# A change to a kernel

A Trainium2 kernel in raw Bass. Each change is traced through the code before it is run; then its result is given, and at the end why.

## The inputs

From the reference program:

~~~python
kernel_name = 'mk_seq_postln_d1_jaxref_r4_934021'
_drawn_inputs = setup_inputs
def setup_inputs(seed: int=0):
    np.random.seed(seed)
    _w = jnp.asarray
    def _L0_attn_setup():
        import jax, jax.numpy as jnp
        import numpy as np
        B, T, D_MODEL = (2, 256, 256)
        H, DEPTH = (8, 5)
        DH = D_MODEL // H
        key = jax.random.key(seed)
        k_x, k_wp, k_bp, k_wv, k_wo = jax.random.split(key, 5)
        x = jax.random.normal(k_x, (B, T, D_MODEL), dtype=jnp.float32)
        Wp = jax.random.normal(k_wp, (D_MODEL, H * DEPTH), dtype=jnp.float32) * 0.02
        bp = jnp.zeros((H * DEPTH,), dtype=jnp.float32)
        Wv = jax.random.normal(k_wv, (D_MODEL, D_MODEL), dtype=jnp.float32) * 0.02
        Wo = jax.random.normal(k_wo, (D_MODEL, D_MODEL), dtype=jnp.float32) * 0.02
        return {'x': x, 'Wp': Wp, 'bp': bp, 'Wv': Wv, 'Wo': Wo}
    _L0_attn_in = _L0_attn_setup()
    def _L0_ffn_setup():
        import jax, jax.numpy as jnp
        import numpy as np
        DIM = 256
        HIDDEN = 768
        SCALE = 1.0 / 127.0
        def _dequant(w_int, dtype):
            return w_int.astype(dtype) * jnp.asarray(SCALE, dtype)
        key = jax.random.key(seed)
        k_x, k_g, k_u, k_d = jax.random.split(key, 4)
        x = jax.random.normal(k_x, (4, 512, DIM), dtype=jnp.float32)
        w_gate = jax.random.randint(k_g, (HIDDEN, DIM), -127, 128, dtype=jnp.int32)
        w_up = jax.random.randint(k_u, (HIDDEN, DIM), -127, 128, dtype=jnp.int32)
        w_down = jax.random.randint(k_d, (DIM, HIDDEN), -127, 128, dtype=jnp.int32)
        return {'x': x, 'w_gate': w_gate, 'w_up': w_up, 'w_down': w_down}
    _L0_ffn_in = _L0_ffn_setup()
    _d = {'L0_attn_x': _L0_attn_in['x'], 'L0_attn_Wp': _L0_attn_in['Wp'], 'L0_attn_bp': _L0_attn_in['bp'], 'L0_attn_Wv': _L0_attn_in['Wv'], 'L0_attn_Wo': _L0_attn_in['Wo'], 'L0_ffn_w_gate': _L0_ffn_in['w_gate'], 'L0_ffn_w_up': _L0_ffn_in['w_up'], 'L0_ffn_w_down': _L0_ffn_in['w_down']}
    _x0 = _d['L0_attn_x']
    _d['L0_attn_x'] = jax.random.normal(jax.random.fold_in(jax.random.key(seed), 1), (8, 1024, 256), dtype=_x0.dtype)
    del _x0
    return _d
def setup_inputs(seed=0):
    import zlib
    import numpy as np
    out = dict(_drawn_inputs(seed))
    spreads = {'L0_attn_bp': (0.0, 0.8)}
    factors = {'L0_attn_Wp': 8.0, 'L0_attn_Wv': 4.439, 'L0_attn_Wo': 4.431}
    for name, (base, spread) in spreads.items():
        noise = np.random.default_rng([zlib.crc32(name.encode()), seed]).standard_normal(out[name].shape)
        drawn = base * np.exp(spread * noise) if base else spread * noise
        out[name] = jnp.asarray(drawn.astype(out[name].dtype))
    for name, factor in factors.items():
        out[name] = (out[name] * factor).astype(out[name].dtype)
    return out
~~~

## The kernel

This version passes the check below. Parts that the changes do not touch are left out, as marked.

~~~python
from contextlib import ExitStack
import concourse.bass as bass
from concourse import mybir
P = 128
ALU = mybir.AluOpType
ACT = mybir.ActivationFunctionType
AX = mybir.AxisListType
F32 = mybir.dt.float32
F16 = mybir.dt.float16
BF16 = mybir.dt.bfloat16
I32 = mybir.dt.int32
RMAX = bass.bass_isa.ReduceOp.max
DEPTH = 5
NF = 2 ** DEPTH
QUANT = 1.0 / 127.0
EPS = 1e-5
CH = 512
P_SLOTS = 3
HSLOTS = 3
LAG = 2
def seq_postln_kernel(nc, x, xT, Wp, bp, Wv, Wo, wgT, wuT, wdT, out):
    B, T, D = x.shape
    H = Wp.shape[1] // DEPTH
    DH = D // H
    F = wgT.shape[1]
    NT = T // P
    KD = D // P
    NG = H // 4
    NC = T // CH
    TC = CH // P
    M1 = F // P
    HD = H * DEPTH
    HT = NT // 2
    VZ = D + HD
    assert DH == 32 and NF == 32 and KD == 2 and NG == 2 and NC == 2 and M1 == 6 and NT == 8
    CHUNKS = [(c, g) for c in range(NC) for g in range(NG)]
    STEPS = [(q, c, g, j) for q, (c, g) in enumerate(CHUNKS) for j in range(TC * (c + 1))]
    NS = len(STEPS)
    NQ = len(CHUNKS)
    DIAG = [i for i, (q, c, g, j) in enumerate(STEPS) if j >= TC * c]
    LAST = {q: max(i for i, s in enumerate(STEPS) if s[0] == q) for q in range(NQ)}
    GROUP_END = {g: max(i for i, s in enumerate(STEPS) if s[2] == g) + 1 for g in range(NG)}
    GATES = NC * M1
    STACK_DMAS = 4 * 2
    def gate_pair(d, n):
        return [("gate", d, n), ("tanh", d, n), ("up", d, n), ("hidden", d, n)]
    def halves(d, n):
        return [("hid_hi", d, n), ("hid_lo", d, n)]
    def turn_x1(d, c):
        return [(kind, d, c, k) for k in range(KD) for kind in ("turn_x1", "split_x1")]
    def turn_f(d, g, c):
        return [("turn_f", d, g, c), ("phi", d, g, c)]
    def vz(d, *tiles):
        return [(kind, d, t) for t in tiles for kind in ("vz", "vz_out")]
    def project(d, c):
        return [(kind, d, c, s) for s in range(2) for kind in ("project", "residual")]
    def down(d, c, s):
        return [("down", d, c, s), ("ffn_residual", d, c, s)]
    def norm(ln, d, c):
        return [("stats", ln, d, c), ("rsqrt", ln, d, c)]
    BETWEEN = {
# ... lines 62 to 87 left out
    BATCH_AT = {"stats": 2, "rsqrt": 2, "apply": 2}
    def between(b, i):
        found = []
        for what, *n in BETWEEN[i]:
            at = BATCH_AT.get(what, 1) - 1
            n[at] += b
            if 0 <= n[at] < B and (what not in ("load_x", "load_xT") or n[at] > 0):
                found += [(what, *n)]
        return found
    def first_projections():
        plan = [("scale",)]
        for h in range(2):
            plan += vz(0, *range(HT * h, HT * (h + 1))) + [("bias", 0, h), ("squash", 0, h), ("features", 0, h)]
        for c in range(NC):
            for g in range(NG):
                plan += turn_f(0, g, c)
        plan += [("phi_store", 0, 0), ("stack", 0, 0), ("phi_store", 0, 1), ("load_xT", 1)]
        return plan
    def attention(s):
        b, i = divmod(s, NS)
        plan = []
        if b < B:
            plan += [("scores", b, i), ("exps", b, i)]
            if i in DIAG:
                plan += [("mask", b, i)]
            if s == 0:
                plan += [("weights",)]
        plan += between(b, i)
        if LAG <= s < B * NS + LAG:
            b, i = divmod(s - LAG, NS)
            plan += [("weigh", b, i)] + [("normalise", b, q) for q in range(NQ) if LAST[q] == i]
        return plan
    SLOTS_ALL = (B + 1) * NS
    PLAN = first_projections()
    for s in range(SLOTS_ALL):
        PLAN += attention(s)
    FIRST_GATE = min(n for n, e in enumerate(PLAN) if e[0] == "gate")
    MISC, misc_uses = {}, [0, 0]
    for what, *n in PLAN:
        if what in ("scale", "vz", "turn_f", "project", "turn_x1", "gate", "up", "down"):
            k = len(MISC) % 2
            MISC[(what, *n)] = (k, misc_uses[k])
            misc_uses[k] += 1
    NORM = {tuple(n): at for at, n in enumerate([n for what, *n in PLAN if what == "stats"])}
    with ExitStack() as ctx:
        def sb(name, shape, dt):
            return ctx.enter_context(nc.sbuf_tensor(name, shape, dt))
        def sem(name):
            return ctx.enter_context(nc.semaphore(name))
        xT_sb = sb("xT_sb", [P, KD, T], F32)
        x_sb = sb("x_sb", [P, NT, D], F32)
        vz_sb = sb("vz_sb", [P, 2, NT, VZ], F32)
        z_sb = sb("z_sb", [P, NT, HD], F32)
# ... lines 141 to 155 left out
        WN = KD * F
        HB = M1 * CH // 2
# ... lines 158 to 163 left out
        w_int = [work[:, n * WN:(n + 1) * WN].bitcast(I32) for n in range(3)]
        w_rest = work[:, 3 * WN:4 * WN]
        wvp_sb = sb("wvp_sb", [P, KD, VZ], F32)
        bp_sb = sb("bp_sb", [P, HD], F32)
        wo_sb = sb("wo_sb", [P, KD, D], F32)
        w_parts = sb("w_parts", [P, 3, 3, WN], BF16)
# ... lines 170 to 178 left out
        w_max = sb("w_max", [P, 4], F32)
        w_gmax = sb("w_gmax", [P, 4], F32)
        rest_max = sb("rest_max", [P, 3], F32)
# ... lines 182 to 187 left out
        slot = [ctx.enter_context(nc.psum_tensor(f"slot{n}", [P, 2, CH], F32)) for n in range(2)]
        ctx_ps = ctx.enter_context(nc.psum_tensor("ctx_ps", [P, CH], F32))
        den_ps = ctx.enter_context(nc.psum_tensor("den_ps", [P, CH], F32))
        misc = [ctx.enter_context(nc.psum_tensor(f"misc{n}", [P, CH], F32)) for n in range(2)]
        xT_in = sem("xT_in")
        x_in = sem("x_in")
        weights_in = sem("weights_in")
        ints_in = sem("ints_in")
        wo_in = sem("wo_in")
        phi_stored = [sem(f"phi{g}_stored") for g in range(NG)]
        stacks_in = [sem(f"stacks{g}_in") for g in range(NG)]
# ... lines 199 to 202 left out
        misc_filled = [sem(f"misc{n}_filled") for n in range(2)]
        misc_drained = [sem(f"misc{n}_drained") for n in range(2)]
        slot_filled = [sem(f"slot{n}_filled") for n in range(2)]
        slot_drained = [sem(f"slot{n}_drained") for n in range(2)]
        z_ready = sem("z_ready")
        u_ready = sem("u_ready")
        feat_ready = sem("feat_ready")
        phi_hi_ready = sem("phi_hi_ready")
# ... lines 211 to 227 left out
        split_step = sem("split_step")
        w_max_ready = sem("w_max_ready")
# ... lines 230 to 232 left out
        phi_dram = nc.dram_tensor("phi_dram", (2, H * NF, T), F16, kind="Internal").ap()
        x_v = x.rearrange("b (t p) d -> b p t d", p=P)
        xT_v = xT.rearrange("b (k p) t -> b p k t", p=P)
# ... lines 236 to 238 left out
        def _(sp):
            def load_xT(b):
                k, n = MISC["vz", b - 1, NT - 1]
                sp.wait_ge(misc_filled[k], n + 1)
                sp.dma_start(xT_sb[:, :, :], xT_v[b, :, :, :]).then_inc(xT_in, 16)
            def load_x(b):
                k, n = MISC["project", b - 1, 1, 1]
                sp.wait_ge(misc_drained[k], n + 1)
                sp.dma_start(x_sb[:, :, :], x_v[b, :, :, :]).then_inc(x_in, 16)
            def phi_store(b, g):
                for c in range(NC):
                    k, n = MISC["turn_f", b, g, c]
                    sp.wait_ge(misc_drained[k], n + 1)
                if b >= 1:
                    sp.wait_ge(stacks_in[g], 16 * STACK_DMAS * b)
                for r, part in enumerate((phi_hi, phi_lo)):
                    sp.dma_start(phi_dram[r, g * P:(g + 1) * P, :], part[:, g, :]).then_inc(phi_stored[g], 16)
            def stack(b, g):
                if b >= 1:
                    sp.wait_ge(slot_filled[1], NS * (b - 1) + GROUP_END[g])
                sp.wait_ge(phi_stored[g], 16 * 2 * (b + 1))
                for q in range(4):
                    for dest, r in ((key_stack, q // 2), (query_stack, q % 2)):
                        sp.dma_start(dest[32 * q:32 * q + 32, 4 * g:4 * g + 4, :],
                                     phi_dram[r, g * P:(g + 1) * P, :].rearrange("(h p) n -> p h n", p=NF))\
                            .then_inc(stacks_in[g], 16)
            def store(b, c):
                sp.wait_ge(ln_done, TC * (NORM[1, b, c] + 1))
                sp.dma_start(out_v[b, :, TC * c:TC * (c + 1), :],
                             x1[:, TC * c:TC * (c + 1), :]).then_inc(out_stored[c], 16)
            sp.dma_start(xT_sb[:, :, :], xT_v[0, :, :, :]).then_inc(xT_in, 16)
            sp.dma_start(wvp_sb[:, :, 0:D], Wv.rearrange("(k p) n -> p k n", p=P)).then_inc(weights_in, 16)
            sp.dma_start(wvp_sb[:, :, D:VZ], Wp.rearrange("(k p) n -> p k n", p=P)).then_inc(weights_in, 16)
            sp.dma_start(bp_sb[:, :], bp.rearrange("(a n) -> a n", a=1).partition_broadcast(P)).then_inc(weights_in, 16)
            for n, w in enumerate((wgT, wuT)):
                sp.dma_start(w_int[n].rearrange("p (k n) -> p k n", k=KD),
                             w.rearrange("(k p) n -> p k n", p=P)).then_inc(ints_in, 16)
            sp.dma_start(w_int[2].rearrange("p (m n) -> p m n", m=M1),
                         wdT.rearrange("(m p) n -> p m n", p=P)).then_inc(ints_in, 16)
            sp.dma_start(wo_sb[:, :, :], Wo.rearrange("(k p) n -> p k n", p=P)).then_inc(wo_in, 16)
            sp.dma_start(x_sb[:, :, :], x_v[0, :, :, :]).then_inc(x_in, 16)
            for what, *n in PLAN:
                if what == "load_xT":
                    load_xT(*n)
                elif what == "load_x":
                    load_x(*n)
                elif what == "phi_store":
                    phi_store(*n)
                elif what == "stack":
                    stack(*n)
                elif what == "store":
                    store(*n)
            for c in range(NC):
                sp.wait_ge(out_stored[c], 16 * B)
        @block.gpsimd
        def _(pool):
            pool.memset(ident[:, :], 0.0).then_inc(ident_ready, 1)
            pool.memset(neg_half[:, :], -0.5).then_inc(consts_ready, 1)
            pool.memset(ones[:, :], 1.0).then_inc(consts_ready, 1)
            pool.wait_ge(ident_ready, 1)
            pool.affine_select(out=ident[:, :], in_=ident[:, :], compare_op=ALU.not_equal, fill=1.0,
                               base=0, pattern=[[-1, P]], channel_multiplier=1).then_inc(ident_ready, 1)
            def mask(b, i):
                q, c, g, j = STEPS[i]
                off = P * j - CH * c
                s = NS * b + i
                for p in range(2):
                    pool.wait_ge(slot_drained[p], s + 1)
                tile = probs[:, s % P_SLOTS, :, off:off + P]
                pool.affine_select(out=tile, in_=tile, compare_op=ALU.is_ge, fill=0.0, base=0,
                                   pattern=[[0, 4], [1, P]], channel_multiplier=-1).then_inc(masked, 1)
            def rsqrt(ln, b, c):
                pool.wait_ge(var_ready, NORM[ln, b, c] + 1)
                pool.tensor_tensor(rstd[:, :], var_eps[:, :], neg_half[:, :], ALU.pow).then_inc(rstd_ready, 1)
            def hidden_lo(b, n):
                pool.wait_ge(hid_hi_ready, GATES * b + n + 1)
                pool.tensor_tensor(hid_lo[:, n % M1, :], hid[:, n % HSLOTS, :],
                                   hid_hi[:, n % M1, :], ALU.subtract).then_inc(hid_lo_ready, 1)
            for what, *n in PLAN:
                if what == "mask":
                    mask(*n)
                elif what == "rsqrt":
                    rsqrt(*n)
                elif what == "hid_lo":
                    hidden_lo(*n)
                elif what == "weights":
                    pool.wait_ge(w_max_ready, 4)
                    pool.partition_all_reduce(w_gmax[:, :], w_max[:, :], P, RMAX).then_inc(w_gmax_ready, 1)
        @block.scalar
        def _(act):
            def vz_out(b, t):
                k, n = MISC["vz", b, t]
                act.wait_ge(misc_filled[k], n + 1)
                act.activation(vz_sb[:, b % 2, t, :], misc[k][:, 0:VZ], ACT.Copy).then_inc(misc_drained[k], 1)
            def squash(b, h):
                act.wait_ge(z_ready, 2 * b + h + 1)
                act.activation(u_sb[:, HT * H * h:HT * H * (h + 1), :].rearrange("p a d -> p (a d)"),
                               z_sb[:, HT * h:HT * (h + 1), :].rearrange("p t n -> p (t n)"),
                               ACT.Tanh, scale=0.5).then_inc(u_ready, 1)
            def phi_high(b, g, c):
                k, n = MISC["turn_f", b, g, c]
                act.wait_ge(misc_filled[k], n + 1)
                if b == 0 and g == 0 and c == 0:
                    act.wait_ge(scale_ready, 1)
                if b >= 1 and c == 0:
                    act.wait_ge(phi_stored[g], 16 * 2 * b)
                act.activation(phi_hi[:, g, CH * c:CH * (c + 1)], misc[k][:, :], ACT.Copy,
                               scale=feat_scale[:, 0:1]).then_inc(phi_hi_ready, 1)
            def exps(b, i):
                q, c, g, j = STEPS[i]
                off = max(P * j - CH * c, 0)
                s = NS * b + i
                if s >= P_SLOTS:
                    act.wait_ge(pv_done, s - P_SLOTS + 1)
                for p in range(2):
                    act.wait_ge(slot_filled[p], s + 1)
                    act.activation(probs[:, s % P_SLOTS, 2 * p:2 * p + 2, off:CH],
                                   slot[p][:, :, off:CH], ACT.Exp).then_inc(slot_drained[p], 1)
            def x1_high(b, c, k2):
                k, n = MISC["turn_x1", b, c, k2]
                act.wait_ge(misc_filled[k], n + 1)
                act.activation(x1T_hi[:, k2, CH * c:CH * (c + 1)], misc[k][:, :],
                               ACT.Copy).then_inc(x1T_hi_ready, 1)
            def gate_tanh(b, n):
                k, u = MISC["gate", b, n]
                act.wait_ge(misc_filled[k], u + 1)
                act.activation(tanh_g[:, n % 2, :], misc[k][:, :], ACT.Tanh,
                               scale=0.5 * QUANT).then_inc(tanh_ready, 1)
            def hidden_hi(b, n):
                k, u = MISC["up", b, n]
                act.wait_ge(misc_drained[k], u + 1)
                act.activation(hid_hi[:, n % M1, :], hid[:, n % HSLOTS, :], ACT.Copy).then_inc(hid_hi_ready, 1)
            for what, *n in PLAN:
                if what == "vz_out":
                    vz_out(*n)
                elif what == "squash":
                    squash(*n)
                elif what == "phi":
                    phi_high(*n)
                elif what == "exps":
                    exps(*n)
                elif what == "split_x1":
                    x1_high(*n)
                elif what == "tanh":
                    gate_tanh(*n)
                elif what == "hid_hi":
                    hidden_hi(*n)
        @block.vector
        def _(dve):
            def bias_add(b, h):
                for t in (HT * (h + 1) - 2, HT * (h + 1) - 1):
                    k, n = MISC["vz", b, t]
                    dve.wait_ge(misc_drained[k], n + 1)
                dve.tensor_tensor(z_sb[:, HT * h:HT * (h + 1), :], vz_sb[:, b % 2, HT * h:HT * (h + 1), D:VZ],
                                  bp_sb[:, :].rearrange("p (a n) -> p a n", a=1).to_broadcast([P, HT, HD]),
                                  ALU.add).then_inc(z_ready, 1)
            def features(b, h):
                rows = slice(HT * H * h, HT * H * (h + 1))
                dve.wait_ge(u_ready, 2 * b + h + 1)
                for m in range(DEPTH):
                    w = 2 ** m
                    if m >= 1:
                        dve.wait_ge(feat_ready, DEPTH * (2 * b + h) + m)
                    dve.tensor_tensor(feat[:, rows, w:2 * w], feat[:, rows, 0:w],
                                      u_sb[:, rows, m:m + 1].to_broadcast([P, HT * H, w]),
                                      ALU.mult).then_inc(feat_ready, 1)
            def phi_low(b, g, c):
                k, n = MISC["turn_f", b, g, c]
                cols = slice(CH * c, CH * (c + 1))
                dve.wait_ge(phi_hi_ready, NG * NC * b + NG * c + g + 1)
                dve.scalar_tensor_tensor(out=phi_lo[:, g, cols], in0=misc[k][:, :],
                                         scalar=feat_scale[:, 0:1], in1=phi_hi[:, g, cols],
                                         op0=ALU.mult, op1=ALU.subtract).then_inc(misc_drained[k], 1)
            def normalise(b, q):
                c, g = CHUNKS[q]
                Q = NQ * b + q
                dve.wait_ge(pv_done, NS * b + LAST[q] + 1)
                if Q >= 1:
                    dve.wait_ge(ctxT_ready, Q)
                dve.tensor_copy(ctx_raw[:, :], ctx_ps[:, :]).then_inc(ctx_out, 1)
                dve.transpose(den_turned[:, :, :].rearrange("p a n -> p (a n)"), den_ps[:, :]).then_inc(den_out, 1)
                dve.wait_ge(den_out, Q + 1)
                dve.reciprocal(den_recip[:, :, :], den_turned[:, :, 0:1]).then_inc(den_recip_ready, 1)
                dve.wait_ge(den_recip_ready, Q + 1)
                dve.transpose(den_inv[:, :].rearrange("p (a n) -> p a n", n=32),
                              den_recip[:, :, :].to_broadcast([P, CH // 32, 32])).then_inc(den_inv_ready, 1)
                dve.wait_ge(den_inv_ready, Q + 1)
                dve.wait_ge(ctx_out, Q + 1)
                dve.tensor_tensor(ctxT[:, g, :], ctx_raw[:, :], den_inv[:, :], ALU.mult)\
                    .then_inc(ctxT_ready, 1)
            def residual(b, c, s):
                k, n = MISC["project", b, c, s]
                t = TC * c + 2 * s
                if s == 0:
                    dve.wait_ge(x_in, 16 * (b + 1))
                    if b >= 1:
                        dve.wait_ge(out_stored[c], 16 * b)
                dve.wait_ge(misc_filled[k], n + 1)
                dve.tensor_tensor(x1[:, t:t + 2, :], misc[k][:, :].rearrange("p (t n) -> p t n", t=2),
                                  x_sb[:, t:t + 2, :], ALU.add).then_inc(misc_drained[k], 1)
            def ffn_residual(b, c, s):
                k, n = MISC["down", b, c, s]
                t = TC * c + 2 * s
                dve.wait_ge(misc_filled[k], n + 1)
                dve.scalar_tensor_tensor(out=x1[:, t:t + 2, :].rearrange("p t n -> p (t n)"),
                                         in0=misc[k][:, :], scalar=out_scale[:, 0:1],
                                         in1=x1[:, t:t + 2, :].rearrange("p t n -> p (t n)"),
                                         op0=ALU.mult, op1=ALU.add).then_inc(misc_drained[k], 1)
# ... lines 447 to 460 left out
            def apply(ln, b, c):
                dve.wait_ge(rstd_ready, NORM[ln, b, c] + 1)
                for t in range(TC):
                    row = x1[:, TC * c + t, :]
                    dve.tensor_scalar(row, row, mv[:, t, 0:1], rstd[:, t:t + 1],
                                      ALU.subtract, ALU.mult).then_inc(ln_done, 1)
            def x1_low(b, c, k2):
                k, n = MISC["turn_x1", b, c, k2]
                cols = slice(CH * c, CH * (c + 1))
                dve.wait_ge(x1T_hi_ready, KD * (NC * b + c) + k2 + 1)
                dve.tensor_tensor(x1T_lo[:, k2, cols], misc[k][:, :], x1T_hi[:, k2, cols],
                                  ALU.subtract).then_inc(misc_drained[k], 1)
            def hidden(b, n):
                at = GATES * b + n
                k, u = MISC["gate", b, n]
                dve.wait_ge(tanh_ready, at + 1)
                if at >= 2:
                    k2, u2 = MISC[("up", *divmod(at - 2, GATES))]
                    dve.wait_ge(misc_drained[k2], u2 + 1)
                dve.scalar_tensor_tensor(out=gated[:, n % 2, :], in0=tanh_g[:, n % 2, :], scalar=1.0,
                                         in1=misc[k][:, :], op0=ALU.add, op1=ALU.mult)\
                    .then_inc(misc_drained[k], 1)
                dve.wait_ge(misc_drained[k], u + 1)
                k, u = MISC["up", b, n]
                dve.wait_ge(misc_filled[k], u + 1)
                if at >= HSLOTS:
                    dve.wait_ge(hid_lo_ready, at - HSLOTS + 1)
                dve.scalar_tensor_tensor(out=hid[:, n % HSLOTS, :], in0=gated[:, n % 2, :],
                                         scalar=hid_scale[:, 0:1], in1=misc[k][:, :],
                                         op0=ALU.mult, op1=ALU.mult).then_inc(misc_drained[k], 1)
            def constants():
                dve.memset(feat[:, :, 0:1], 1.0)
# ... lines 493 to 498 left out
                k, n = MISC["scale",]
                dve.wait_ge(misc_filled[k], n + 1)
                dve.tensor_copy(feat_scale[:, :], misc[k][:, 0:1]).then_inc(misc_drained[k], 1)
                dve.wait_ge(misc_drained[k], n + 1)
                dve.sem_inc(scale_ready, 1)
                dve.wait_ge(weights_in, 16 * 3)
            def split_weights():
                dve.wait_ge(ints_in, 16 * 3)
                for n in range(3):
                    dve.tensor_copy(w_parts[:, n, 0, :], w_int[n]).then_inc(split_step, 1)
                    dve.tensor_reduce(w_max[:, n:n + 1], w_int[n], AX.X, ALU.max,
                                      apply_absolute_value=True).then_inc(w_max_ready, 1)
                    dve.wait_ge(split_step, 3 * n + 1)
                    dve.tensor_tensor(w_rest[:, :], w_int[n], w_parts[:, n, 0, :], ALU.subtract)\
                        .then_inc(split_step, 1)
                    dve.wait_ge(split_step, 3 * n + 2)
                    dve.tensor_reduce(rest_max[:, n:n + 1], w_rest[:, :], AX.X, ALU.max,
                                      apply_absolute_value=True).then_inc(split_step, 1)
                    dve.wait_ge(split_step, 3 * n + 3)
                dve.tensor_reduce(w_max[:, 3:4], rest_max[:, :], AX.X, ALU.max).then_inc(w_max_ready, 1)
                dve.wait_ge(w_gmax_ready, 1)
                chain = 0
                def scaled(ins):
                    nonlocal chain
                    chain += 1
                    ins.then_inc(ffn_scale_step, 1)
                    dve.wait_ge(ffn_scale_step, chain)
                scaled(dve.tensor_scalar(w_one[:, :], w_gmax[:, 0:2], 1.0, None, ALU.max))
                scaled(dve.tensor_tensor(w_prod[:, :], w_one[:, 0:1], w_one[:, 1:2], ALU.mult))
                scaled(dve.reciprocal(w_inv[:, :], w_prod[:, :]))
                scaled(dve.tensor_scalar(hid_scale[:, :], w_inv[:, :], 0.25, None, ALU.mult))
                scaled(dve.tensor_scalar(out_scale[:, :], w_prod[:, :], 2.0 * QUANT ** 3, None, ALU.mult))
                scaled(dve.tensor_scalar(wide[:, :], w_gmax[0:1, 3:4], 0.0, None, ALU.is_gt))
                rest_left = dve.value_load(wide[0:1, 0:1], min_val=0, max_val=1)
                with dve.If(rest_left == 1):
                    steps = 9
                    for n in range(3):
                        dve.tensor_tensor(w_rest[:, :], w_int[n], w_parts[:, n, 0, :], ALU.subtract)\
                            .then_inc(split_step, 1)
                        dve.wait_ge(split_step, steps + 4 * n + 1)
                        dve.tensor_copy(w_parts[:, n, 1, :], w_rest[:, :]).then_inc(split_step, 1)
                        dve.wait_ge(split_step, steps + 4 * n + 2)
                        dve.tensor_tensor(w_rest[:, :], w_rest[:, :], w_parts[:, n, 1, :], ALU.subtract)\
                            .then_inc(split_step, 1)
                        dve.wait_ge(split_step, steps + 4 * n + 3)
                        dve.tensor_copy(w_parts[:, n, 2, :], w_rest[:, :]).then_inc(split_step, 1)
                        dve.wait_ge(split_step, steps + 4 * n + 4)
                dve.end_ifs()
                dve.tensor_copy(w_one[:, :], w_gmax[:, 0:2]).then_inc(weights_split, 1)
            for what, *n in PLAN:
# ... lines 549 to 554 left out
                elif what == "phi":
                    phi_low(*n)
                elif what == "weights":
                    split_weights()
                elif what == "normalise":
                    normalise(*n)
                elif what == "residual":
# ... lines 562 to 573 left out
        def _(pe):
            def claim(*name):
                k, n = MISC[name]
                if n >= 1:
                    pe.wait_ge(misc_drained[k], n)
                return k
            def scale():
                pe.wait_ge(consts_ready, 3)
                pe.wait_ge(ident_ready, 2)
                k, _ = MISC["scale",]
                pe.matmul(misc[k][:, 0:1], scale_row[:, :], ones[0:1, 0:1], start=True, stop=True)\
                    .then_inc(misc_filled[k], 1)
                pe.wait_ge(weights_in, 16 * 3)
            def project_in(b, t):
                k = claim("vz", b, t)
                if t == 0:
                    pe.wait_ge(xT_in, 16 * (b + 1))
                for d in range(KD):
                    mm = pe.matmul(misc[k][:, 0:VZ], xT_sb[:, d, t * P:(t + 1) * P], wvp_sb[:, d, :],
                                   start=(d == 0), stop=(d == KD - 1))
                mm.then_inc(misc_filled[k], 1)
            def turn_features(b, g, c):
                pe.wait_ge(feat_ready, DEPTH * (2 * b + c + 1))
                tiles = feat[:, :, :].rearrange("p (t h) f -> p t (h f)", h=H)
                k = claim("turn_f", b, g, c)
                for t in range(TC):
                    mm = pe.transpose(misc[k][:, t * P:(t + 1) * P],
                                      tiles[:, TC * c + t, g * P:(g + 1) * P], ident[:, :])
                mm.then_inc(misc_filled[k], 1)
            def scores(b, i):
                q, c, g, j = STEPS[i]
                off = max(P * j - CH * c, 0)
                s = NS * b + i
                if c == 0 and j == 0:
                    pe.wait_ge(stacks_in[g], 16 * STACK_DMAS * (b + 1))
                for p in range(2):
                    if s >= 1:
                        pe.wait_ge(slot_drained[p], s)
                    for k in range(2):
                        h = 4 * g + 2 * p + k
                        mm = pe.matmul(slot[p][:, k, off:CH], key_stack[:, h, P * j:P * (j + 1)],
                                       query_stack[:, h, CH * c + off:CH * (c + 1)], start=True, stop=True)
                    mm.then_inc(slot_filled[p], 1)
            def weigh(b, i):
                q, c, g, j = STEPS[i]
                off = max(P * j - CH * c, 0)
                first, final = j == 0, j == TC * (c + 1) - 1
                s = NS * b + i
                if i == 0:
                    pe.wait_ge(u_ready, 2 * (b + 1))
                if i in DIAG:
                    pe.wait_ge(masked, len(DIAG) * b + DIAG.index(i) + 1)
                else:
                    for p in range(2):
                        pe.wait_ge(slot_drained[p], s + 1)
                for sums, taken in ((ctx_ps, ctx_out), (den_ps, den_out)):
                    if first and NQ * b + q >= 1:
                        pe.wait_ge(taken, NQ * b + q)
                    for k in range(4):
                        h = 4 * g + k
                        w = vz_sb[:, b % 2, j, 32 * h:32 * h + 32] if taken is ctx_out else ones[:, :]
                        mm = pe.matmul(sums[32 * k:32 * k + 32, off:CH], w,
                                       probs[:, s % P_SLOTS, k, off:CH], start=first, stop=final)
                mm.then_inc(pv_done, 1)
            def project(b, c, s):
                if s == 0:
                    pe.wait_ge(ctxT_ready, NQ * b + NG * (c + 1))
                    if b == 0 and c == 0:
                        pe.wait_ge(wo_in, 16)
                k = claim("project", b, c, s)
                for t in (2 * s, 2 * s + 1):
                    for g in range(NG):
                        mm = pe.matmul(misc[k][:, (t % 2) * D:(t % 2 + 1) * D],
                                       ctxT[:, g, t * P:(t + 1) * P], wo_sb[:, g, :],
                                       start=(g == 0), stop=(g == NG - 1))
                mm.then_inc(misc_filled[k], 1)
            def turn_x1(b, c, k2):
                pe.wait_ge(ln_done, TC * (NORM[0, b, c] + 1))
                k = claim("turn_x1", b, c, k2)
                for t in range(TC):
                    mm = pe.transpose(misc[k][:, t * P:(t + 1) * P],
                                      x1[:, TC * c + t, k2 * P:(k2 + 1) * P], ident[:, :])
                mm.then_inc(misc_filled[k], 1)
            def gate_up(what, b, n, parts):
                w = ("gate", "up").index(what)
                c, m = divmod(n, M1)
                if w == 0 and m == 0:
                    for k2 in range(KD):
                        k, u = MISC["turn_x1", b, c, k2]
                        pe.wait_ge(misc_drained[k], u + 1)
                k = claim(what, b, n)
                terms = [(a, e, d) for e in range(parts) for d in range(KD) for a in (x1T_hi, x1T_lo)]
                for at, (a, e, d) in enumerate(terms):
                    mm = pe.matmul(misc[k][:, :], w_parts[:, w, e, d * F + m * P:d * F + (m + 1) * P],
                                   a[:, d, CH * c:CH * (c + 1)], start=(at == 0), stop=(at == len(terms) - 1))
                mm.then_inc(misc_filled[k], 1)
            def down(b, c, s, parts):
                pe.wait_ge(hid_lo_ready, GATES * b + M1 * (c + 1))
                k = claim("down", b, c, s)
                for t in (2 * s, 2 * s + 1):
                    terms = [(a, e, m) for e in range(parts) for m in range(M1) for a in (hid_hi, hid_lo)]
                    for at, (a, e, m) in enumerate(terms):
                        mm = pe.matmul(misc[k][:, (t % 2) * D:(t % 2 + 1) * D],
                                       a[:, m, t * P:(t + 1) * P],
                                       w_parts[:, 2, e, m * D:(m + 1) * D],
                                       start=(at == 0), stop=(at == len(terms) - 1))
                mm.then_inc(misc_filled[k], 1)
            def walk(plan, parts=None):
                for what, *n in plan:
                    if what == "scale":
                        scale()
                    elif what == "vz":
                        project_in(*n)
                    elif what == "turn_f":
                        turn_features(*n)
# ... lines 689 to 707 left out
_OUTS = [((8, 1024, 256), 'float32')]
def kernel(L0_attn_x, L0_attn_Wp, L0_attn_bp, L0_attn_Wv, L0_attn_Wo, L0_ffn_w_gate, L0_ffn_w_up, L0_ffn_w_down):
# ... lines 710 to 722 left out
    for name, a in lay.items():
        a = _np.ascontiguousarray(a)
        arrays[f"in_{name}_dram"] = a
        args.append(nc.dram_tensor(f"in_{name}_dram", a.shape, _mybir.dt.from_np(a.dtype), kind="ExternalInput").ap())
    for i, (shape, dtype) in enumerate(_OUTS):
        dt = _mybir.dt.from_np(_np.dtype(dtype))
        args.append(nc.dram_tensor(f"out_{i}_dram", shape, dt, kind="ExternalOutput").ap())
# ... lines 730 to 733 left out
~~~

## The check

Each version is built for the chip and then run in the instruction-level simulator with its race detector on. The run must end, and the outputs must be finite and agree with the reference within bounds. A version can fail by a data race, a semaphore race, a deadlock, NaN or inf, wrong values, a read of memory that it has not written, or a refusal by the build. The simulator fills memory that was never written with NaN and refuses most reads of bytes that still belong to an earlier tile. The race detector takes semaphore waits and drains, with what follows from them, as order. Queue order serves between TensorE's matmuls and transposes, except in the row-tile case below; on another engine it does not order a compute instruction's write after an earlier compute instruction's read, whatever the distance. It also counts as data races, when nothing orders them, two engines on one PSUM bank and 32-partition quadrant, reads included; two matmuls from different row tiles of one tiling mode into one bank and quadrant; and two Pool instructions in which different Q7 cores both read or both write the same 16 partitions, the cores being counted from each operand's start partition. A wait on an engine's compute instruction covers its earlier compute instructions. Most reads of SBUF or PSUM bytes last written under another tensor's name are refused, padding included.

## Change 1, to the kernel above

~~~diff
--- before.py
+++ after.py
@@ -42,6 +42,7 @@
     GROUP_END = {g: max(i for i, s in enumerate(STEPS) if s[2] == g) + 1 for g in range(NG)}
     GATES = NC * M1
     STACK_DMAS = 4 * 2
+    SPLIT_AT = (0, 6, 10, 14)
     def gate_pair(d, n):
         return [("gate", d, n), ("tanh", d, n), ("up", d, n), ("hidden", d, n)]
     def halves(d, n):
@@ -91,18 +92,16 @@
         for what, *n in BETWEEN[i]:
             at = BATCH_AT.get(what, 1) - 1
             n[at] += b
-            if 0 <= n[at] < B and (what not in ("load_x", "load_xT") or n[at] > 0):
+            if 0 <= n[at] < B and (what not in ("load_x", "load_xT", "stack") or n[at] > 0):
                 found += [(what, *n)]
         return found
     def first_projections():
-        plan = [("scale",)]
-        for h in range(2):
-            plan += vz(0, *range(HT * h, HT * (h + 1))) + [("bias", 0, h), ("squash", 0, h), ("features", 0, h)]
-        for c in range(NC):
-            for g in range(NG):
-                plan += turn_f(0, g, c)
-        plan += [("phi_store", 0, 0), ("stack", 0, 0), ("phi_store", 0, 1), ("load_xT", 1)]
-        return plan
+        def paths(c):
+            return [("paths", 0, c), ("bias", 0, c), ("squash", 0, c), ("features", 0, c)]
+        return ([("scale",)] + paths(0) + vz(0, 0, 1) + turn_f(0, 0, 0) + [("phi_store", 0, 0, 0), ("stack", 0, 0, 0)]
+                + turn_f(0, 1, 0) + paths(1) + vz(0, 2, 3) + [("phi_store", 0, 1, 0), ("stack", 0, 1, 0)]
+                + turn_f(0, 0, 1) + turn_f(0, 1, 1) + vz(0, 4, 5, 6, 7)
+                + [("phi_store", 0, 0, 1), ("phi_store", 0, 1, 1), ("stack", 0, 0, 1), ("stack", 0, 1, 1), ("load_xT", 1)])
     def attention(s):
         b, i = divmod(s, NS)
         plan = []
@@ -110,8 +109,8 @@
             plan += [("scores", b, i), ("exps", b, i)]
             if i in DIAG:
                 plan += [("mask", b, i)]
-            if s == 0:
-                plan += [("weights",)]
+            if s in SPLIT_AT:
+                plan += [("weights", SPLIT_AT.index(s))]
         plan += between(b, i)
         if LAG <= s < B * NS + LAG:
             b, i = divmod(s - LAG, NS)
@@ -124,10 +123,11 @@
     FIRST_GATE = min(n for n, e in enumerate(PLAN) if e[0] == "gate")
     MISC, misc_uses = {}, [0, 0]
     for what, *n in PLAN:
-        if what in ("scale", "vz", "turn_f", "project", "turn_x1", "gate", "up", "down"):
+        if what in ("scale", "paths", "vz", "turn_f", "project", "turn_x1", "gate", "up", "down"):
             k = len(MISC) % 2
             MISC[(what, *n)] = (k, misc_uses[k])
             misc_uses[k] += 1
+    TURNS = {tuple(n): at for at, n in enumerate([n for what, *n in PLAN if what == "turn_f"])}
     NORM = {tuple(n): at for at, n in enumerate([n for what, *n in PLAN if what == "stats"])}
     with ExitStack() as ctx:
         def sb(name, shape, dt):
@@ -191,7 +191,9 @@
         misc = [ctx.enter_context(nc.psum_tensor(f"misc{n}", [P, CH], F32)) for n in range(2)]
         xT_in = sem("xT_in")
         x_in = sem("x_in")
-        weights_in = sem("weights_in")
+        wp_in = sem("wp_in")
+        wv_in = sem("wv_in")
+        bp_in = sem("bp_in")
         ints_in = sem("ints_in")
         wo_in = sem("wo_in")
         phi_stored = [sem(f"phi{g}_stored") for g in range(NG)]
@@ -245,38 +247,42 @@
                 k, n = MISC["project", b - 1, 1, 1]
                 sp.wait_ge(misc_drained[k], n + 1)
                 sp.dma_start(x_sb[:, :, :], x_v[b, :, :, :]).then_inc(x_in, 16)
-            def phi_store(b, g):
-                for c in range(NC):
-                    k, n = MISC["turn_f", b, g, c]
+            def phi_store(b, g, c=None):
+                for half in range(NC) if c is None else (c,):
+                    k, n = MISC["turn_f", b, g, half]
                     sp.wait_ge(misc_drained[k], n + 1)
                 if b >= 1:
-                    sp.wait_ge(stacks_in[g], 16 * STACK_DMAS * b)
+                    sp.wait_ge(stacks_in[g], 16 * STACK_DMAS * (b + 1))
+                cols = slice(0, T) if c is None else slice(CH * c, CH * (c + 1))
                 for r, part in enumerate((phi_hi, phi_lo)):
-                    sp.dma_start(phi_dram[r, g * P:(g + 1) * P, :], part[:, g, :]).then_inc(phi_stored[g], 16)
-            def stack(b, g):
+                    sp.dma_start(phi_dram[r, g * P:(g + 1) * P, cols], part[:, g, cols]).then_inc(phi_stored[g], 16)
+            def stack(b, g, c=None):
                 if b >= 1:
                     sp.wait_ge(slot_filled[1], NS * (b - 1) + GROUP_END[g])
-                sp.wait_ge(phi_stored[g], 16 * 2 * (b + 1))
+                sp.wait_ge(phi_stored[g], 16 * 2 * (b + 2 if c is None else c + 1))
+                cols = slice(0, T) if c is None else slice(CH * c, CH * (c + 1))
                 for q in range(4):
                     for dest, r in ((key_stack, q // 2), (query_stack, q % 2)):
-                        sp.dma_start(dest[32 * q:32 * q + 32, 4 * g:4 * g + 4, :],
-                                     phi_dram[r, g * P:(g + 1) * P, :].rearrange("(h p) n -> p h n", p=NF))\
+                        sp.dma_start(dest[32 * q:32 * q + 32, 4 * g:4 * g + 4, cols],
+                                     phi_dram[r, g * P:(g + 1) * P, cols].rearrange("(h p) n -> p h n", p=NF))\
                             .then_inc(stacks_in[g], 16)
             def store(b, c):
                 sp.wait_ge(ln_done, TC * (NORM[1, b, c] + 1))
                 sp.dma_start(out_v[b, :, TC * c:TC * (c + 1), :],
                              x1[:, TC * c:TC * (c + 1), :]).then_inc(out_stored[c], 16)
-            sp.dma_start(xT_sb[:, :, :], xT_v[0, :, :, :]).then_inc(xT_in, 16)
-            sp.dma_start(wvp_sb[:, :, 0:D], Wv.rearrange("(k p) n -> p k n", p=P)).then_inc(weights_in, 16)
-            sp.dma_start(wvp_sb[:, :, D:VZ], Wp.rearrange("(k p) n -> p k n", p=P)).then_inc(weights_in, 16)
-            sp.dma_start(bp_sb[:, :], bp.rearrange("(a n) -> a n", a=1).partition_broadcast(P)).then_inc(weights_in, 16)
-            for n, w in enumerate((wgT, wuT)):
-                sp.dma_start(w_int[n].rearrange("p (k n) -> p k n", k=KD),
-                             w.rearrange("(k p) n -> p k n", p=P)).then_inc(ints_in, 16)
-            sp.dma_start(w_int[2].rearrange("p (m n) -> p m n", m=M1),
-                         wdT.rearrange("(m p) n -> p m n", p=P)).then_inc(ints_in, 16)
-            sp.dma_start(wo_sb[:, :, :], Wo.rearrange("(k p) n -> p k n", p=P)).then_inc(wo_in, 16)
-            sp.dma_start(x_sb[:, :, :], x_v[0, :, :, :]).then_inc(x_in, 16)
+            sp.dma_start(wvp_sb[:, :, D:VZ], Wp.rearrange("(k p) n -> p k n", p=P)).then_inc(wp_in, 16)
+            sp.dma_start(xT_sb[:, :, 0:CH], xT_v[0, :, :, 0:CH]).then_inc(xT_in, 16)
+            sp.dma_start(bp_sb[:, :], bp.rearrange("(a n) -> a n", a=1).partition_broadcast(P)).then_inc(bp_in, 16)
+            sp.dma_start(wvp_sb[:, :, 0:D], Wv.rearrange("(k p) n -> p k n", p=P)).then_inc(wv_in, 16)
+            sp.dma_start(xT_sb[:, :, CH:T], xT_v[0, :, :, CH:T]).then_inc(xT_in, 16)
+            def load_rest():
+                for n, w in enumerate((wgT, wuT)):
+                    sp.dma_start(w_int[n].rearrange("p (k n) -> p k n", k=KD),
+                                 w.rearrange("(k p) n -> p k n", p=P)).then_inc(ints_in, 16)
+                sp.dma_start(w_int[2].rearrange("p (m n) -> p m n", m=M1),
+                             wdT.rearrange("(m p) n -> p m n", p=P)).then_inc(ints_in, 16)
+                sp.dma_start(wo_sb[:, :, :], Wo.rearrange("(k p) n -> p k n", p=P)).then_inc(wo_in, 16)
+                sp.dma_start(x_sb[:, :, :], x_v[0, :, :, :]).then_inc(x_in, 16)
             for what, *n in PLAN:
                 if what == "load_xT":
                     load_xT(*n)
@@ -286,6 +292,8 @@
                     phi_store(*n)
                 elif what == "stack":
                     stack(*n)
+                    if n == [0, 1, 0]:
+                        load_rest()
                 elif what == "store":
                     store(*n)
             for c in range(NC):
@@ -321,7 +329,7 @@
                     rsqrt(*n)
                 elif what == "hid_lo":
                     hidden_lo(*n)
-                elif what == "weights":
+                elif what == "weights" and n[0] == 2:
                     pool.wait_ge(w_max_ready, 4)
                     pool.partition_all_reduce(w_gmax[:, :], w_max[:, :], P, RMAX).then_inc(w_gmax_ready, 1)
         @block.scalar
@@ -329,7 +337,8 @@
             def vz_out(b, t):
                 k, n = MISC["vz", b, t]
                 act.wait_ge(misc_filled[k], n + 1)
-                act.activation(vz_sb[:, b % 2, t, :], misc[k][:, 0:VZ], ACT.Copy).then_inc(misc_drained[k], 1)
+                cols = D if b == 0 else VZ
+                act.activation(vz_sb[:, b % 2, t, 0:cols], misc[k][:, 0:cols], ACT.Copy).then_inc(misc_drained[k], 1)
             def squash(b, h):
                 act.wait_ge(z_ready, 2 * b + h + 1)
                 act.activation(u_sb[:, HT * H * h:HT * H * (h + 1), :].rearrange("p a d -> p (a d)"),
@@ -341,7 +350,7 @@
                 if b == 0 and g == 0 and c == 0:
                     act.wait_ge(scale_ready, 1)
                 if b >= 1 and c == 0:
-                    act.wait_ge(phi_stored[g], 16 * 2 * b)
+                    act.wait_ge(phi_stored[g], 16 * 2 * (b + 1))
                 act.activation(phi_hi[:, g, CH * c:CH * (c + 1)], misc[k][:, :], ACT.Copy,
                                scale=feat_scale[:, 0:1]).then_inc(phi_hi_ready, 1)
             def exps(b, i):
@@ -386,6 +395,18 @@
         @block.vector
         def _(dve):
             def bias_add(b, h):
+                if b == 0:
+                    k, n = MISC["paths", 0, h]
+                    if h == 0:
+                        dve.wait_ge(bp_in, 16)
+                    dve.wait_ge(misc_filled[k], n + 1)
+                    dve.tensor_tensor(z_sb[:, HT * h:HT * (h + 1), :],
+                                      misc[k][:, 0:HT * HD].rearrange("p (t n) -> p t n", n=HD),
+                                      bp_sb[:, :].rearrange("p (a n) -> p a n", a=1).to_broadcast([P, HT, HD]),
+                                      ALU.add).then_inc(misc_drained[k], 1)
+                    dve.wait_ge(misc_drained[k], n + 1)
+                    dve.sem_inc(z_ready, 1)
+                    return
                 for t in (HT * (h + 1) - 2, HT * (h + 1) - 1):
                     k, n = MISC["vz", b, t]
                     dve.wait_ge(misc_drained[k], n + 1)
@@ -405,7 +426,7 @@
             def phi_low(b, g, c):
                 k, n = MISC["turn_f", b, g, c]
                 cols = slice(CH * c, CH * (c + 1))
-                dve.wait_ge(phi_hi_ready, NG * NC * b + NG * c + g + 1)
+                dve.wait_ge(phi_hi_ready, TURNS[b, g, c] + 1)
                 dve.scalar_tensor_tensor(out=phi_lo[:, g, cols], in0=misc[k][:, :],
                                          scalar=feat_scale[:, 0:1], in1=phi_hi[:, g, cols],
                                          op0=ALU.mult, op1=ALU.subtract).then_inc(misc_drained[k], 1)
@@ -501,21 +522,22 @@
                 dve.tensor_copy(feat_scale[:, :], misc[k][:, 0:1]).then_inc(misc_drained[k], 1)
                 dve.wait_ge(misc_drained[k], n + 1)
                 dve.sem_inc(scale_ready, 1)
-                dve.wait_ge(weights_in, 16 * 3)
-            def split_weights():
-                dve.wait_ge(ints_in, 16 * 3)
-                for n in range(3):
-                    dve.tensor_copy(w_parts[:, n, 0, :], w_int[n]).then_inc(split_step, 1)
-                    dve.tensor_reduce(w_max[:, n:n + 1], w_int[n], AX.X, ALU.max,
-                                      apply_absolute_value=True).then_inc(w_max_ready, 1)
-                    dve.wait_ge(split_step, 3 * n + 1)
-                    dve.tensor_tensor(w_rest[:, :], w_int[n], w_parts[:, n, 0, :], ALU.subtract)\
-                        .then_inc(split_step, 1)
-                    dve.wait_ge(split_step, 3 * n + 2)
-                    dve.tensor_reduce(rest_max[:, n:n + 1], w_rest[:, :], AX.X, ALU.max,
-                                      apply_absolute_value=True).then_inc(split_step, 1)
-                    dve.wait_ge(split_step, 3 * n + 3)
-                dve.tensor_reduce(w_max[:, 3:4], rest_max[:, :], AX.X, ALU.max).then_inc(w_max_ready, 1)
+            def split_weight(n):
+                if n == 0:
+                    dve.wait_ge(ints_in, 16 * 3)
+                dve.tensor_copy(w_parts[:, n, 0, :], w_int[n]).then_inc(split_step, 1)
+                dve.tensor_reduce(w_max[:, n:n + 1], w_int[n], AX.X, ALU.max,
+                                  apply_absolute_value=True).then_inc(w_max_ready, 1)
+                dve.wait_ge(split_step, 3 * n + 1)
+                dve.tensor_tensor(w_rest[:, :], w_int[n], w_parts[:, n, 0, :], ALU.subtract)\
+                    .then_inc(split_step, 1)
+                dve.wait_ge(split_step, 3 * n + 2)
+                dve.tensor_reduce(rest_max[:, n:n + 1], w_rest[:, :], AX.X, ALU.max,
+                                  apply_absolute_value=True).then_inc(split_step, 1)
+                dve.wait_ge(split_step, 3 * n + 3)
+                if n == 2:
+                    dve.tensor_reduce(w_max[:, 3:4], rest_max[:, :], AX.X, ALU.max).then_inc(w_max_ready, 1)
+            def ffn_scales():
                 dve.wait_ge(w_gmax_ready, 1)
                 chain = 0
                 def scaled(ins):
@@ -555,7 +577,10 @@
                 elif what == "phi":
                     phi_low(*n)
                 elif what == "weights":
-                    split_weights()
+                    if n[0] < 3:
+                        split_weight(*n)
+                    else:
+                        ffn_scales()
                 elif what == "normalise":
                     normalise(*n)
                 elif what == "residual":
@@ -583,13 +608,26 @@
                 k, _ = MISC["scale",]
                 pe.matmul(misc[k][:, 0:1], scale_row[:, :], ones[0:1, 0:1], start=True, stop=True)\
                     .then_inc(misc_filled[k], 1)
-                pe.wait_ge(weights_in, 16 * 3)
+            def paths(b, h):
+                k = claim("paths", b, h)
+                if h == 0:
+                    pe.wait_ge(wp_in, 16)
+                pe.wait_ge(xT_in, 16 * (h + 1))
+                for t in range(HT):
+                    for d in range(KD):
+                        mm = pe.matmul(misc[k][:, HD * t:HD * (t + 1)],
+                                       xT_sb[:, d, (HT * h + t) * P:(HT * h + t + 1) * P], wvp_sb[:, d, D:VZ],
+                                       start=(d == 0), stop=(d == KD - 1))
+                mm.then_inc(misc_filled[k], 1)
             def project_in(b, t):
                 k = claim("vz", b, t)
                 if t == 0:
-                    pe.wait_ge(xT_in, 16 * (b + 1))
+                    pe.wait_ge(xT_in, 16 if b == 0 else 16 * (b + 2))
+                    if b == 0:
+                        pe.wait_ge(wv_in, 16)
+                cols = D if b == 0 else VZ
                 for d in range(KD):
-                    mm = pe.matmul(misc[k][:, 0:VZ], xT_sb[:, d, t * P:(t + 1) * P], wvp_sb[:, d, :],
+                    mm = pe.matmul(misc[k][:, 0:cols], xT_sb[:, d, t * P:(t + 1) * P], wvp_sb[:, d, 0:cols],
                                    start=(d == 0), stop=(d == KD - 1))
                 mm.then_inc(misc_filled[k], 1)
             def turn_features(b, g, c):
@@ -604,8 +642,8 @@
                 q, c, g, j = STEPS[i]
                 off = max(P * j - CH * c, 0)
                 s = NS * b + i
-                if c == 0 and j == 0:
-                    pe.wait_ge(stacks_in[g], 16 * STACK_DMAS * (b + 1))
+                if j == 0 and (c == 0 or b == 0):
+                    pe.wait_ge(stacks_in[g], 16 * STACK_DMAS * (c + 1 if b == 0 else b + 2))
                 for p in range(2):
                     if s >= 1:
                         pe.wait_ge(slot_drained[p], s)
@@ -619,7 +657,10 @@
                 off = max(P * j - CH * c, 0)
                 first, final = j == 0, j == TC * (c + 1) - 1
                 s = NS * b + i
-                if i == 0:
+                if b == 0 and g == 0 and j >= TC * c:
+                    k, n = MISC["vz", 0, j]
+                    pe.wait_ge(misc_drained[k], n + 1)
+                elif i == 0:
                     pe.wait_ge(u_ready, 2 * (b + 1))
                 if i in DIAG:
                     pe.wait_ge(masked, len(DIAG) * b + DIAG.index(i) + 1)
@@ -682,6 +723,8 @@
                 for what, *n in plan:
                     if what == "scale":
                         scale()
+                    elif what == "paths":
+                        paths(*n)
                     elif what == "vz":
                         project_in(*n)
                     elif what == "turn_f":
~~~

### Trace

1. The hunks in order.
 - `SPLIT_AT = (0, 6, 10, 14)`: the slots where weight splitting is issued.
 - `between`: drops `stack` events of batch 0.
 - `first_projections`: new order with `paths`, plus per-half `phi_store` and `stack` for batch 0.
 - `attention`: four `weights` events instead of one.
 - `MISC` gains `paths`; `TURNS` numbers the `turn_f` events.
 - `weights_in` becomes `wp_in`, `wv_in`, `bp_in`.
 - SP: `phi_store` and `stack` take a half; `phi_stored[g]` and `stacks_in[g]` counts grow; the xT load is split in two on `xT_in`; `load_rest` is issued later.
 - Pool: the all-reduce runs at `weights` 2.
 - ACT: `vz_out` narrows to D columns for batch 0; the `phi_high` wait moves.
 - DVE: `bias_add` for batch 0 reads PSUM; `phi_low` uses `TURNS`; the split is cut into parts.
 - PE: new `paths`; new waits in `project_in`, `scores` and `weigh`; dispatch in `walk`.

2. MISC banks at the start. Entries alternate: scale (0,0), paths0 (1,0), vz0 (0,1), vz1 (1,1), turn_f(0,0,0) (0,2), turn_f(0,1,0) (1,2), paths1 (0,3), vz2 (1,3), vz3 (0,4). Does each use have exactly one drain increment? Scale: DVE copy. Paths: DVE add. vz: ACT. turn_f: DVE `phi_low`. Each one increments once, and `claim` waits `misc_drained[k] >= n` before the next fill, so increments from two engines on one bank stay chained.

3. The new `paths` matmuls. HT = 4 and HD = 40, so columns 0:160 of one bank are used, 640 bytes. Each of the four groups runs d = 0 with start and d = 1 with stop before the next group starts. A later start clears bits only, not data, and no finished group adds again. The DVE add reads one PSUM input plus the broadcast `bp_sb`, and writes `z_sb`. `z_ready` rises by `sem_inc` after `dve.wait_ge(misc_drained[k], n + 1)`, so the data has landed. This closes.

4. `xT_in` in batch 0. SP issues, with no wait between them:
 `sp.dma_start(xT_sb[:, :, 0:CH], ...).then_inc(xT_in, 16)` and later `sp.dma_start(xT_sb[:, :, CH:T], ...).then_inc(xT_in, 16)`.
 PE in `paths(0, 0)` does `pe.wait_ge(xT_in, 16 * (h + 1))`, that is 16, and then reads `xT_sb[:, d, 0:512]`. Can the value 16 be formed otherwise than by the first half? Each DMA raises the semaphore by one per SDMA engine as that engine finishes. If 12 engines of the first DMA and 4 of the second have posted, the count is 16 while first-half bytes are missing.
 Could something order the second DMA after the PE wait? SP's statements between them are the `bp_sb` and `wvp_sb` starts, and neither is a wait. Could the SP queue give FIFO completion? The Trainium skill's DMA page says completion is not FIFO per issuing engine, and that two in-flight DMAs sharing a semaphore can let such a wait pass before the earlier one has landed. `wp_in` covers only Wp. Nothing closes this: a wait at 16 with 32 in flight.

5. Was this shape already in the passing code? There `xT_in` had one DMA for batch 0, and `load_xT(1)` waited for the last vz fill, which follows PE's `xT_in` wait. `weights_in` had three DMAs but was awaited at 48, the full total, as `ints_in` still is. The intermediate wait is new.

6. `stacks_in[g]` in batch 0. `stack(0,0,0)` issues 8 DMAs, +128; `stack(0,0,1)` issues 8 more. `scores(0, 0)` waits `16 * STACK_DMAS * (c + 1)` = 128. Before the second set, SP waits on `misc_drained` of the turns and on `phi_stored[g] >= 64`. Does any of these imply that the first 8 stack DMAs completed? PE's first `scores` comes after vz7 in the plan, and SP does not wait for it. Still, the second set is issued only once the first has landed, so 128 cannot be met by a mix. This is not the same fault, for either g = 0 or g = 1.

7. `phi_stored[g]`. `phi_store(0,0,0)` posts 32 and `stack(0,0,0)` waits 32 on SP before any later store of group 0 is issued. The second pair gives 64 and is awaited at 64. Batch 1: the store's `stacks_in` wait is 128 * 2 = 256, all of batch 0. Its stores bring 96, and `16 * 2 * (b + 2)` = 96. `phi_high` waits 64 at b = 1. Scores at b = 1 wait 384, the total. These counts agree.

8. Later `xT_in` counts. After batch 0 the value is 32; `load_xT(1)` gives 48, and `project_in(1, 0)` waits `16 * (b + 2)` = 48. Right. vz2 and vz3 come after `paths(1)`, which waits 32, and vz4 to vz7 come later still. vz0 and vz1 wait `wv_in`; bytes D:VZ are covered by `wp_in` at `paths(0)`, ahead on the same queue. `load_xT(1)` waits for the fill of vz7, after all batch-0 reads on PE.

9. `weigh` in batch 0 without the `u_ready` wait. For g = 0, c = 0, j = 0..3 it waits for the drain of vz j; for c = 1, j = 4..7 likewise. Group 1 comes later and rereads the same tiles, so it is covered. The columns read, 32h to 32h+32, lie in 0:256, which `vz_out` wrote. Columns D:VZ of batch 0 have no reader now, since `bias_add` returns early.

10. `phi_low` and `TURNS`. Batch-0 order is (0,0), (1,0), (0,1), (1,1), giving 1, 2, 3, 4; ACT increments in the same plan order. Features for half 0 reach 5 and half 1 reach 10, matching `DEPTH * (2 * b + c + 1)`. Fine.

11. The weight split. `split_step` gets 3 per n, with waits at 3n+1, 3n+2, 3n+3, so 9 before the `If`, matching `steps = 9`. `w_max_ready` reaches 4 at n = 2, slot 10, where Pool's event also stands. Could DVE reach slot 14 too late for the first gate, or could `work` be reused earlier? `BETWEEN` and the views of `work` are in lines left out, so this stays open and carries no weight.

12. `load_rest` runs on `n == [0, 1, 0]`, a list from star-unpacking, and `stack(0, 1, 0)` is in the plan exactly once. `ints_in` 48 and `wo_in` 16 are reached, and none of the awaited DVE work stands ahead of it in a cycle.

13. Weighing. The first fault met is step 4: PE's wait for 16 on `xT_in` with two unordered DMAs incrementing it. The instructions carry it on every schedule, and it is a wait that different increments can meet, so a semaphore race is the likely report ahead of the data race on `xT_sb` it would cause. The forecast is a failure by semaphore race; the remaining doubt is how the detector orders DMAs of one queue.

Verdict before the run: it fails with a semaphore race (chance of passing: 12 in 100).

### Result

The version failed with a semaphore race.

~~~text
SemaphoreRace: PE (I-4895) waits for semaphore $100 xT_in >= 16, which can be met by SP (I-53) (incremented it to 16) and also by SP (I-56) (incremented it to 32): on hardware the wait may pass after either.
~~~

## Trying a fix

Step 4 found this: I-53 and I-56 are SP's two halves of `xT_sb`, and PE's I-4895 is the wait of `paths(0, 0)` for 16 on `xT_in` ($100). The tail needs its own semaphore. On `stacks_in[g]` SP is also made to wait for 128 before the second set.

~~~diff
--- before.py
+++ after.py
@@ -191,4 +191,5 @@
         misc = [ctx.enter_context(nc.psum_tensor(f"misc{n}", [P, CH], F32)) for n in range(2)]
         xT_in = sem("xT_in")
+        xT_tail_in = sem("xT_tail_in")
         x_in = sem("x_in")
         wp_in = sem("wp_in")
@@ -260,4 +261,6 @@
                 if b >= 1:
                     sp.wait_ge(slot_filled[1], NS * (b - 1) + GROUP_END[g])
+                elif c:
+                    sp.wait_ge(stacks_in[g], 16 * STACK_DMAS * c)
                 sp.wait_ge(phi_stored[g], 16 * 2 * (b + 2 if c is None else c + 1))
                 cols = slice(0, T) if c is None else slice(CH * c, CH * (c + 1))
@@ -275,5 +278,5 @@
             sp.dma_start(bp_sb[:, :], bp.rearrange("(a n) -> a n", a=1).partition_broadcast(P)).then_inc(bp_in, 16)
             sp.dma_start(wvp_sb[:, :, 0:D], Wv.rearrange("(k p) n -> p k n", p=P)).then_inc(wv_in, 16)
-            sp.dma_start(xT_sb[:, :, CH:T], xT_v[0, :, :, CH:T]).then_inc(xT_in, 16)
+            sp.dma_start(xT_sb[:, :, CH:T], xT_v[0, :, :, CH:T]).then_inc(xT_tail_in, 16)
             def load_rest():
                 for n, w in enumerate((wgT, wuT)):
@@ -613,5 +616,5 @@
                 if h == 0:
                     pe.wait_ge(wp_in, 16)
-                pe.wait_ge(xT_in, 16 * (h + 1))
+                pe.wait_ge(xT_tail_in if h else xT_in, 16)
                 for t in range(HT):
                     for d in range(KD):
@@ -623,5 +626,5 @@
                 k = claim("vz", b, t)
                 if t == 0:
-                    pe.wait_ge(xT_in, 16 if b == 0 else 16 * (b + 2))
+                    pe.wait_ge(xT_in, 16 * (b + 1))
                     if b == 0:
                         pe.wait_ge(wv_in, 16)
~~~

Each half of `xT_sb` has its own count; `xT_in` gains 16 per batch, and `load_xT(1)` still follows the fill of vz7, which follows both PE waits. On `stacks_in[g]`, increments past 128 follow the first 128, so the wait in `scores` is safe; SP waits only for its own issued DMAs, so no cycle arises. One more semaphore is used. The remaining risk is a second fault around the split weights, whose `BETWEEN` slots and `work` views are left out. Chance of passing: 84 in 100.

The patched version passed the check.

The run confirms that the patched lines pass together; no hunk was tested alone, and the patched version was not run on a chip. It cures the count on `xT_in`. The added wait on `stacks_in[g]` gives up no overlap of a group's two sets of stack DMAs in batch 0, since SP's wait for 64 on `phi_stored[g]` already keeps them apart. The first try states as fact that I-4895 is the wait in `paths(0, 0)`; this is likely but not certain, since `project_in` also waited for 16. The feared fault around the split weights did not appear.

## Why change 1 failed

The deciding rule comes from the message and the Trainium skill's DMA page: a DMA's 16 is one increment per SDMA engine, engines finish independently, and two in-flight DMAs can fill an intermediate count. Before the change, batch 0 had one xT load, and `load_xT(1)` followed PE's wait.

A chip could meet this fault: the page reports stale partitions in this pattern, and here the matmuls could read columns of `xT_sb` not yet landed (not run).

The trace in hindsight. The forecast's cause is the one reported, and step 4 decided it. The result settles step 13's doubt for this pair: the detector does not order the increments of I-53 and I-56, two DMAs of one queue with no wait between them.

Step 6 found no second fault: 128 is awaited on `stacks_in[g]`, but the second set is issued only after SP's wait for 64 on `phi_stored[g]`. In the patched version SP also waits for 128 before it issues the second set. An increment that a wait did not count is safe when it is ordered after those that it counted.

Step 7's counts for `phi_stored` hold: 32, 64, then 96. Step 11 rested on left-out lines and said so.

To carry over. When several DMAs, or the parts of one load, share a semaphore and are awaited one at a time, check that each later one is ordered after the earlier ones have landed or after the wait for them has passed. If it is ordered after neither, a partial count does not prove that the earlier ones have landed, while the full total does.
